# A change to a kernel

A Trainium2 kernel in raw Bass. Each change is traced through the code before it is run; then its result is given, and at the end why.

## The inputs

From the reference program:

~~~python
kernel_name = 'mk_xattn_seq_d4_seqx_r8_95a095'
~~~

The reference program's inputs, by name, type and shape:

~~~text
x: float32 [8, 128, 256]
ctx_2048: float32 [8, 128, 256]
mask_BxS2_bf1: bool [8, 128]
mask_BxS2_ik0: int32 [8, 128]
mask_1x1xSxS2_fc1: float32 [1, 1, 128, 128]
mask_Bx1xSxS2_ff1: float32 [8, 1, 128, 128]
L0_xattn_ln1_w: float32 [256]
L0_xattn_ln1_b: float32 [256]
L0_xattn_q_w: float32 [256, 256]
L0_xattn_q_b: float32 [256]
L0_xattn_k_w: float32 [256, 256]
L0_xattn_k_b: float32 [256]
L0_xattn_v_w: float32 [256, 256]
L0_xattn_v_b: float32 [256]
L0_xattn_cproj_w: float32 [256, 256]
L0_xattn_cproj_b: float32 [256]
L0_xattn_ln2_w: float32 [256]
L0_xattn_ln2_b: float32 [256]
L0_xattn_fc_w: float32 [256, 1024]
L0_xattn_fc_b: float32 [1024]
L0_xattn_proj_w: float32 [1024, 256]
L0_xattn_proj_b: float32 [256]
L1_xattn_q_w: float32 [256, 256]
L1_xattn_q_b: float32 [256]
L1_xattn_kv_w: float32 [256, 512]
L1_xattn_kv_b: float32 [512]
L1_xattn_out_w: float32 [256, 256]
L1_xattn_out_b: float32 [256]
L1_xattn_postnorm_w: float32 [256]
L1_xattn_mlp_w1: float32 [256, 1024]
L1_xattn_mlp_b1: float32 [1024]
L1_xattn_mlp_w2: float32 [1024, 256]
L1_xattn_mlp_b2: float32 [256]
L2_xattn_ln1_scale: float32 [256]
L2_xattn_ln1_offset: float32 [256]
L2_xattn_wq1: float32 [256, 2048]
L2_xattn_bq1: float32 [2048]
L2_xattn_wk1: float32 [256, 2048]
L2_xattn_bk1: float32 [2048]
L2_xattn_wv1: float32 [256, 2048]
L2_xattn_bv1: float32 [2048]
L2_xattn_wo1: float32 [2048, 256]
L2_xattn_bo1: float32 [256]
L2_xattn_bias_k1: float32 [1, 1, 16, 128]
L2_xattn_bias_v1: float32 [1, 1, 16, 128]
L2_xattn_ln2_scale: float32 [256]
L2_xattn_ln2_offset: float32 [256]
L2_xattn_wq2: float32 [256, 2048]
L2_xattn_bq2: float32 [2048]
L2_xattn_wk2: float32 [256, 2048]
L2_xattn_bk2: float32 [2048]
L2_xattn_wv2: float32 [256, 2048]
L2_xattn_bv2: float32 [2048]
L2_xattn_wo2: float32 [2048, 256]
L2_xattn_bo2: float32 [256]
L2_xattn_bias_k2: float32 [1, 1, 16, 128]
L2_xattn_bias_v2: float32 [1, 1, 16, 128]
L2_xattn_ln_mlp_scale: float32 [256]
L2_xattn_ln_mlp_offset: float32 [256]
L2_xattn_w_fc1: float32 [256, 1024]
L2_xattn_b_fc1: float32 [1024]
L2_xattn_w_fc2: float32 [1024, 256]
L2_xattn_b_fc2: float32 [256]
L3_xattn_ln1_s: float32 [256]
L3_xattn_ln1_b: float32 [256]
L3_xattn_w_qkv: float32 [256, 768]
L3_xattn_b_qkv: float32 [768]
L3_xattn_w_ao: float32 [256, 256]
L3_xattn_b_ao: float32 [256]
L3_xattn_ln2_s: float32 [256]
L3_xattn_ln2_b: float32 [256]
L3_xattn_w_q: float32 [256, 256]
L3_xattn_b_q: float32 [256]
L3_xattn_w_kv: float32 [256, 512]
L3_xattn_b_kv: float32 [512]
L3_xattn_w_co: float32 [256, 256]
L3_xattn_b_co: float32 [256]
L3_xattn_ln3_s: float32 [256]
L3_xattn_ln3_b: float32 [256]
L3_xattn_w1: float32 [256, 1024]
L3_xattn_b1: float32 [1024]
L3_xattn_w2: float32 [1024, 256]
L3_xattn_b2: float32 [256]
~~~

## The kernel

This version passes the check below. Parts that the changes do not touch are left out, as marked.

~~~python
import numpy as np
import concourse.bass as bass
from concourse import mybir
from concourse.alu_op_type import AluOpType as ALU
from contextlib import ExitStack, contextmanager
F32 = mybir.dt.float32
F32R = mybir.dt.float32r
ACT = mybir.ActivationFunctionType
AX = mybir.AxisListType
P = 128
B, S, D = 8, 128, 256
H, HD = 16, 16
HK = 128
F = 1024
G = 4
NG = B // G
NS = 2
SB = G // NS
T = SB * S
C = D // P
FC = F // P
HC = P // HD
BANK = 512
BIG = 3.4028234663852886e38
COLS = [("L0_ln1_w", 2), ("L0_ln1_b", 2), ("L0_q_b", 2), ("L0_k_b", 2), ("L0_v_b", 2), ("L0_ln2_w", 2),
# ... lines 26 to 32 left out
NCOL = sum(n for _, n in COLS)
ROWS = ["L0_cproj_b", "L0_proj_b", "L1_out_b", "L1_mlp_b2", "L2_bo1", "L2_bo2", "L2_b_fc2", "L3_b_ao", "L3_b_co",
        "L3_b2"]
WEIGHTS_A = [("L0_q_w", D, D), ("L0_k_w", D, D), ("L0_v_w", D, D), ("L0_cproj_w", D, D), ("L0_fc_w", D, F), ("L0_proj_w", F, D),
             ("L1_q_w", D, D), ("L1_k_w", D, D), ("L1_v_w", D, D), ("L1_out_w", D, D), ("L1_mlp_w1", D, F), ("L1_mlp_w2", F, D)]
WEIGHTS_C = [("L2_w_fc1", D, F), ("L2_w_fc2", F, D), ("L3_w_qkv", D, 3 * D), ("L3_w_ao", D, D), ("L3_w_q", D, D),
             ("L3_w_kv", D, 2 * D), ("L3_w_co", D, D), ("L3_w1", D, F), ("L3_w2", F, D)]
WEIGHT_COLS = sum(k // P * n for _, k, n in WEIGHTS_A)
assert WEIGHT_COLS == sum(k // P * n for _, k, n in WEIGHTS_C)
class Counter:
    def __init__(self, sem, base):
        self.sem, self.base, self.here = sem, base, 0
class Program:
    def __init__(self, nc, ctx, plan):
        self.nc, self.ctx, self.plan, self.found = nc, ctx, plan, {"seed": {}, "events": set()}
        self.engines = {"PE": nc.tensor, "ACT": nc.scalar, "DVE": nc.vector, "POOL": nc.gpsimd, "SP": nc.sync}
        self.counters, self.idle = {}, {}
        self.said = {}
        self.reached = {}
        self.turn, self.step = None, {}
        for name in ["PE", "ACT", "DVE", "POOL"] + list(plan.get("seed", {})):
            self.counter(name)
    def counter(self, name):
        if name not in self.counters:
            sem = self.ctx.enter_context(self.nc.semaphore(f"s_{name}"))
            seed = self.plan.get("seed", {}).get(name, 0)
            if seed:
                self.nc.sync.sem_inc(sem, seed)
            self.counters[name] = Counter(sem, seed)
        return self.counters[name]
    def say(self, name, instr, *events):
        c = self.counter(name)
        by = 1 if name in self.engines else 16
        instr.then_inc(c.sem, by)
        c.here += by
        for event in events:
            self.said[event] = (name, c.here, 0)
            self.found["events"].add(event)
        return instr
    def wait(self, engine, *events):
        most = {}
        for event in events:
            if event not in self.said:
                assert self.turn is None or event not in self.plan.get("events", ()), event
                continue
            name, value, back = self.said[event]
            value -= back * self.step.get(name, 0)
            most[name] = max(most.get(name, value), value)
        for name, value in most.items():
            if self.reached.get((engine, name), value - 1) >= value:
                continue
            self.reached[engine, name] = value
            c = self.counters[name]
            at = c.base + value
            if self.turn is not None and self.step.get(name, 0):
                at = self.turn * self.step[name] + at
            self.engines[engine].wait_ge(c.sem, at)
            if engine == "SP":
                self.wait_ahead(engine)
    def wait_ahead(self, engine):
        if self.turn is None:
            return
        if engine not in self.idle:
            self.idle[engine] = self.ctx.enter_context(self.nc.semaphore(f"idle_{engine}"))
        self.engines[engine].sem_inc(self.idle[engine], 1)
    def everyone(self, but=()):
        for name, c in self.counters.items():
            if name in but or not c.here:
                continue
            for engine in self.engines:
                if self.reached.get((engine, name), c.here - 1) < c.here:
                    self.engines[engine].wait_ge(c.sem, c.base + c.here)
        keep = {n for n in self.counters if n in but}
        self.said = {e: (n, v + 0, b) for e, (n, v, b) in self.said.items() if n in keep}
# ... lines 107 to 111 left out
    def loop(self, name, turns, but=()):
        self.everyone(but)
        plan = self.plan.get(name, {"step": {}, "said": {}})
        self.step = plan["step"]
        for event, (n, v) in plan["said"].items():
            self.said[event] = (n, v, 1)
        with self.nc.Fori(0, turns) as turn:
            self.turn = turn
            yield turn
        step = {n: c.here for n, c in self.counters.items() if c.here and n not in but}
        assert not self.plan or plan["step"] == step, (name, plan["step"], step)
        self.found[name] = {"step": step, "said": {e: (n, v) for e, (n, v, b) in self.said.items() if not b and n not in but}}
        for n, v in step.items():
            self.found["seed"][n] = max(self.found["seed"].get(n, 0), v)
            self.counters[n].base += (turns - 1) * v
        self.turn, self.step, self.reached = None, {}, {}
        self.said = {e: (n, v, 0) for e, (n, v, b) in self.said.items() if not b}
def staged(n, stages, at=None):
    for t in range(n + max(lag for lag, _ in stages)):
        if at and t in at:
            at[t]()
        for lag, stage in stages:
            if 0 <= t - lag < n:
                stage(t - lag)
def build(nc, ins, out, plan):
    with ExitStack() as ctx:
        p = Program(nc, ctx, plan)
        say, wait = p.say, p.wait
        pe, act, dve, pool, sp = nc.tensor, nc.scalar, nc.vector, nc.gpsimd, nc.sync
        def sb(name, shape, where=ctx, dtype=F32):
            return where.enter_context(nc.sbuf_tensor(name, shape, dtype))
        psum = ctx.enter_context(nc.psum_tensor("psum", [P, 8, BANK], F32))
        def bank(k):
            return psum[:, k, :]
        ident = sb("ident", [P, P])
        of_head = sb("of_head", [P, HC])
        cols = sb("cols", [P, NCOL])
        col_rows = sb("col_rows", [P, 2, P])
        rows = sb("rows", [P, len(ROWS), D])
        half = sb("half", [P, SB])
        weights = sb("weights", [P, WEIGHT_COLS])
        x_all = sb("x_all", [P, B, D])
        ctxT_all = sb("ctxT_all", [P, C, B * S])
        hT_all = sb("hT_all", [P, C, B * S])
        col, at = {}, 0
        for name, n in COLS:
            col[name] = cols[:, at:at + n]
            at += n
        def row(name):
            return rows[:, ROWS.index(name), :]
        for k in range(2):
            n = min(P, NCOL - k * P)
            say("dma_setup", sp.dma_start(col_rows[0:n, k, :], ins["cols"][k * P:k * P + n, :]), "cols loaded")
        w = {}
        def place_weights(table):
            at = 0
            for name, k, n in table:
                w[name] = weights[:, at:at + k // P * n].rearrange("p (c n) -> p c n", n=n)
                at += k // P * n
        pool.memset(half[:, :], -0.5)
        say("POOL", pool.memset(ident[:, :], 0.0), "ident cleared")
        say("POOL", pool.memset(of_head[:, :], 1.0), "of_head filled")
        wait("POOL", "ident cleared")
        say("POOL", pool.affine_select(out=ident[:, :], in_=ident[:, :], compare_op=ALU.not_equal, fill=1.0,
                                       base=0, pattern=[[-1, P]], channel_multiplier=1), "ident made")
        wait("POOL", "of_head filled")
        say("POOL", pool.affine_select(out=of_head[:, :], in_=of_head[:, :], compare_op=ALU.is_ge, fill=0.0, base=0,
                                       pattern=[[-HD, HC]], channel_multiplier=1), "of_head cut below")
        wait("POOL", "of_head cut below")
        say("POOL", pool.affine_select(out=of_head[:, :], in_=of_head[:, :], compare_op=ALU.is_ge, fill=0.0, base=HD - 1,
                                       pattern=[[HD, HC]], channel_multiplier=-1), "of_head made")
        wait("PE", "ident made")
        wait("PE", "cols loaded")
        for k in range(2):
            n = min(P, NCOL - k * P)
            say("PE", pe.transpose(bank(1)[:, k * P:k * P + n], col_rows[0:n, k, :], ident[0:n, 0:n]), "cols turned")
        wait("DVE", "cols turned")
        say("DVE", dve.tensor_copy(cols[:, :], bank(1)[:, 0:NCOL]), "cols made")
        wait("DVE", "cols made")
        scale16 = float(1.0 / np.sqrt(np.float32(HD)))
        scaleK = float(1.0 / np.sqrt(np.float32(HK)))
        scale_of = {"L0_q_b": scale16, "L1_q_b": 1.0 / HD, "L3_b_q": scale16, "L2_bq1": scaleK, "L2_bq2": scaleK}
        for name, scale in scale_of.items():
            dve.tensor_scalar(col[name], col[name], scale, None, ALU.mult)
        dve.tensor_scalar(col["L3_b_qkv"][:, 0:C], col["L3_b_qkv"][:, 0:C], scale16, None, ALU.mult)
        for j in "12":
            say("DVE", dve.tensor_tensor(col["L2_bk" + j], col["L2_bk" + j], col["L2_bias_k" + j], ALU.subtract), "cols made")
        lin = {"bank": 0, "engine": 0}
        def next_bank(of):
            lin["bank"] += 1
            return of[lin["bank"] % len(of)]
        def next_engine():
            lin["engine"] += 1
            return ("ACT", "DVE")[lin["engine"] % 2]
        ALL = tuple(range(8))
        UPPER = (4, 5, 6, 7)
        def affine(e, dst, src, scale, bias, *events):
            if e == "ACT":
                i = act.activation(dst, src, ACT.Identity, bias=0.0 if bias is None else bias,
                                   scale=1.0 if scale is None else scale)
            elif bias is None:
                i = dve.tensor_scalar(dst, src, 1.0 if scale is None else scale, None, ALU.mult)
            elif scale is None:
                i = dve.tensor_scalar(dst, src, bias, None, ALU.add)
            else:
                i = dve.tensor_scalar(dst, src, scale, bias, ALU.mult, ALU.add)
            say(e, i, *events)
        def norm(tag, x, batches, xn, st, rms=False):
            eps = 1e-6 if rms else 1e-5
            lo, hi = batches[0], batches[-1] + 1
            mean = st["mv"][:, lo:hi, 0]
            var = st["mv"][:, lo:hi, 1]
            wait("DVE", tag + "x ready")
            for b in batches:
                say("DVE", dve.bn_stats(st["bn"][:, 6 * b:6 * b + 6], x[:, b, :]), tag + "stats")
            wait("DVE", tag + "stats", tag + "ve read")
            p.wait_ahead("DVE")
            for b in batches:
                say("DVE", dve.bn_aggr(st["mv"][:, b, :], st["bn"][:, 6 * b:6 * b + 6]), tag + "moments")
            wait("DVE", tag + "moments")
            if rms:
                say("DVE", dve.tensor_tensor(st["ve"][:, lo:hi], mean, mean, ALU.mult), tag + "mean squared")
                wait("DVE", tag + "mean squared")
                say("DVE", dve.scalar_tensor_tensor(out=st["ve"][:, lo:hi], in0=st["ve"][:, lo:hi], scalar=eps, in1=var,
                                                    op0=ALU.add, op1=ALU.add), tag + "ve")
            else:
                say("DVE", dve.tensor_scalar(st["ve"][:, lo:hi], var, eps, None, ALU.add), tag + "ve")
            wait("POOL", tag + "ve")
            say("POOL", pool.tensor_tensor(st["rstd"][:, lo:hi], st["ve"][:, lo:hi], half[:, 0:hi - lo], ALU.pow),
                tag + "rstd", tag + "ve read")
            wait("DVE", tag + "rstd", tag + "xn turned")
            for b in batches:
                if rms:
                    i = dve.tensor_scalar(xn[:, b, :], x[:, b, :], st["rstd"][:, b:b + 1], None, ALU.mult)
                else:
                    i = dve.tensor_scalar(xn[:, b, :], x[:, b, :], st["mv"][:, b, 0:1], st["rstd"][:, b:b + 1],
                                          ALU.subtract, ALU.mult)
                say("DVE", i, tag + "xn ready", tag + "x normed")
        def to_features(src, ready, turned, dst, dst_ready, dst_free, scale=None, bias=None, banks=ALL, also=None,
                        engine=None):
            k = next_bank(banks)
            wait("PE", ready, f"bank {k} drained")
            for c in range(C):
                for b in range(SB):
                    i = pe.transpose(bank(k)[:, (c * SB + b) * P:(c * SB + b + 1) * P], src[:, b, c * P:(c + 1) * P], ident[:, :])
            say("PE", i, f"bank {k} filled", turned)
            e = engine or next_engine()
            wait(e, f"bank {k} filled", *dst_free)
            for c in range(C):
                affine(e, dst[:, c, :], bank(k)[:, c * T:(c + 1) * T], None if scale is None else scale[:, c:c + 1],
                       None if bias is None else bias[:, c:c + 1], dst_ready, f"bank {k} drained")
            if also is not None:
                affine(e, also, bank(k).rearrange("p (c t) -> p c t", c=C), None, None, f"bank {k} drained")
        def linear_features(wt, src, ready, used, n_out, drain, banks=ALL):
            for m in range(0, n_out, 2):
                k = next_bank(banks)
                wait("PE", ready, f"bank {k} drained")
                for n in range(2):
                    for c in range(C):
                        i = pe.matmul(bank(k)[:, n * T:(n + 1) * T], wt[:, c, (m + n) * P:(m + n + 1) * P], src[:, c, :],
                                      start=c == 0, stop=c == C - 1)
                say("PE", i, f"bank {k} filled", used)
                drain(m, k)
        def linear_tokens(wt, src, ready, used, banks=ALL):
            k = next_bank(banks)
            wait("PE", ready, f"bank {k} drained")
            for b in range(SB):
                for c in range(C):
                    i = pe.matmul(bank(k)[:, b * D:(b + 1) * D], src[:, c, b * P:(b + 1) * P], wt[:, c, :],
                                  start=c == 0, stop=c == C - 1)
            say("PE", i, f"bank {k} filled", used)
            return k
        class Stream:
            def __init__(self, t, where, n_src):
                def b(name, shape):
                    return sb(t + name, shape, where)
                self.t, self.n_src = t, n_src
                self.x, self.xb, self.xn = (b(n, [P, SB, D]) for n in ("x", "xb", "xn"))
                self.hT, self.cT, self.qT = (b(n, [P, C, T]) for n in ("hT", "cT", "qT"))
                self.kT = b("kT", [P, C, n_src, T])
                self.qm = b("qm", [P, C, HC, T])
                self.vaug = b("vaug", [P, n_src, SB, H, HD + 1])
                self.OT = b("OT", [P, SB, C, P])
                self.aT = self.qm[:, 0, :, :]
                self.on = b("on", [P, D])
                self.rec = b("rec", [P, H])
                self.st = {"bn": b("bn", [P, 6 * SB]), "mv": b("mv", [P, SB, 2]), "ve": b("ve", [P, SB]), "rstd": b("rstd", [P, SB])}
                say("POOL", pool.memset(self.vaug[:, :, :, :, HD:HD + 1], 1.0), "ones set")
            def norm(self, x=None, batches=range(SB), rms=False):
                norm(self.t, self.x if x is None else x, list(batches), self.xn, self.st, rms)
            def normed_features(self, scale, bias, banks=ALL):
                t = self.t
                to_features(self.xn, t + "xn ready", t + "xn turned", self.hT, t + "hT ready", [t + "hT used"], scale, bias, banks)
            def residual(self, name):
                t = self.t
                wait("POOL", t + "x ready", t + "xb used", t + "x normed")
                say("POOL", pool.tensor_tensor(self.xb[:, :, :], self.x[:, :, :],
                                               row(name).unsqueeze(1).to_broadcast([P, SB, D]), ALU.add), t + "xb ready", t + "x copied")
            def queries(self, wt, bias, scale, banks=ALL):
                t = self.t
                def drain(m, k):
                    wait("DVE", f"bank {k} filled", t + "qT used")
                    for n in range(2):
                        affine("DVE", self.qT[:, n, :], bank(k)[:, n * T:(n + 1) * T], scale, bias[:, n:n + 1],
                               t + "qT ready", f"bank {k} drained")
                    for n, e in enumerate(("ACT", "DVE")):
                        wait(e, t + "qT ready", t + "qm used", t + "aT used")
                        for j in range(HC):
                            affine(e, self.qm[:, n, j, :], self.qT[:, n, :], of_head[:, j:j + 1], None, t + f"qm {n} ready", t + "qT used")
                linear_features(wt, self.hT, t + "hT ready", t + "hT used", C, drain, banks)
            def keys(self, wt, bias, src, ready, used, s, banks=ALL):
                t = self.t
                def drain(m, k):
                    e = next_engine()
                    wait(e, f"bank {k} filled", t + "kT used")
                    for n in range(2):
                        affine(e, self.kT[:, n, s, :], bank(k)[:, n * T:(n + 1) * T], None, bias[:, n:n + 1], t + f"kT {s} ready",
                               f"bank {k} drained")
                linear_features(wt, src, ready, used, C, drain, banks)
            def values(self, wt, src, ready, used, s, banks=ALL):
                t = self.t
                k = linear_tokens(wt, src, ready, used, banks)
                wait("ACT", f"bank {k} filled", t + "vaug used")
                affine("ACT", self.vaug[:, s, :, :, 0:HD].rearrange("p b h d -> p (b h) d"),
                       bank(k).rearrange("p (g d) -> p g d", d=HD), None, None, t + "vaug ready", f"bank {k} drained")
            def mlp_up(self, w1, b1, func):
                t = self.t
                def drain(m, k):
                    wait("ACT", f"bank {k} filled", t + "aT used", t + "qm used")
                    for n in range(2):
                        say("ACT", act.activation(self.aT[:, m + n, :], bank(k)[:, n * T:(n + 1) * T], func,
                                                  bias=b1[:, m + n:m + n + 1]), t + "aT ready", f"bank {k} drained")
                linear_features(w1, self.hT, t + "hT ready", t + "hT used", FC, drain)
            def mlp_down(self, w2):
                t = self.t
                k = next_bank(ALL)
                wait("PE", t + "aT ready", f"bank {k} drained")
                for b in range(SB):
                    for c in range(FC):
                        i = pe.matmul(bank(k)[:, b * D:(b + 1) * D], self.aT[:, c, b * P:(b + 1) * P], w2[:, c, :],
                                      start=c == 0, stop=c == FC - 1)
                say("PE", i, f"bank {k} filled", t + "aT used")
                wait("DVE", f"bank {k} filled", t + "xb ready", t + "x copied", t + "x turned", t + "x stored")
                say("DVE", dve.tensor_tensor(self.x[:, :, :], bank(k).rearrange("p (b d) -> p b d", b=SB), self.xb[:, :, :],
                                             ALU.add), t + "x ready", t + "xb used", f"bank {k} drained")
        def attention(streams, sh, n_src, mask_stage, v_bias, w_out, into_xb, after, at):
            per = 8 // n_src
            nk = n_src * S
            n_batch = H // per
            units = [(s, b, k * per // HC, k * per % HC, k % 2) for s in streams for b in range(SB) for k in range(n_batch)]
            def drained(r):
                return f"bank {2 * r} drained", f"bank {2 * r + 1} drained"
            def scores(u):
                s, b, c, h0, r = units[u]
                wait("PE", s.t + f"qm {c} ready", *(s.t + f"kT {n} ready" for n in range(n_src)), *drained(r))
                both = psum[:, 2 * r:2 * r + 2, :].rearrange("p g k -> p (g k)")
                for n in range(per):
                    i = pe.matmul(both[:, n * nk:(n + 1) * nk], s.qm[:, c, h0 + n, b * S:(b + 1) * S],
                                  s.kT[:, c, 0:n_src, b * S:(b + 1) * S], start=True, stop=True)
                say("PE", i, f"banks {r} scored", s.t + "qm used", s.t + "kT used")
            def softmax(u):
# ... lines 373 to 376 left out
                sc = psum[:, 2 * r:2 * r + 2, :].rearrange("p g (h k) -> p (g h) k", k=nk)
                wait("DVE", f"banks {r} scored", f"tile {v} turned")
                mask_stage(s, b, sc, tv, per, nk, v, drained(r))
                mx = sh["max"][:, u % 2, 0:per]
                wait("DVE", f"tile {v} masked", f"max {u % 2} used")
                say("DVE", dve.tensor_reduce(mx, tv, AX.X, ALU.max), f"max {u % 2}")
                wait("POOL", f"max {u % 2}")
                say("POOL", pool.tensor_tensor(tv, tv, mx.unsqueeze(2).to_broadcast([P, per, nk]), ALU.subtract),
                    f"tile {v} shifted", f"max {u % 2} used")
                wait("ACT", f"tile {v} shifted")
                say("ACT", act.activation(tile[:, :], tile[:, :], ACT.Exp), f"tile {v} exp")
            def turn(u):
                v = u % len(sh["tiles"])
                for n in range(2):
                    wait("PE", f"tile {v} exp", f"bank {4 + n} drained")
                    for q in range(4):
                        i = pe.transpose(bank(4 + n)[:, q * P:(q + 1) * P], sh["tiles"][v][:, (4 * n + q) * P:(4 * n + q + 1) * P], ident[:, :])
                    say("PE", i, f"bank {4 + n} filled", f"tile {v} turned")
                    wait("ACT", f"bank {4 + n} filled", f"PT {u % 2} used")
                    say("ACT", act.copy(sh["PT"][:, u % 2, n, :], bank(4 + n)), f"PT {u % 2} {n} ready", f"bank {4 + n} drained")
# ... lines 397 to 408 left out
            def last(stage):
                return lambda u: stage(*units[u][0:2]) if u % n_batch == n_batch - 1 else None
            def divide(s, b):
                t = s.t
                ov = bank(6)[:, 0:H * 17].rearrange("p (h d) -> p h d", d=17)
                wait("DVE", "bank 6 filled", t + "on turned")
                say("DVE", dve.reciprocal(s.rec[:, :].unsqueeze(2), ov[:, :, 16:17]), t + "rec")
                wait("DVE", t + "rec")
                say("DVE", dve.tensor_tensor(s.on[:, :].rearrange("p (h d) -> p h d", d=HD), ov[:, :, 0:HD],
                                             s.rec[:, :].unsqueeze(2).to_broadcast([P, H, HD]), ALU.mult), t + "on ready", "bank 6 drained")
            def features(s, b):
                t = s.t
                wait("PE", t + "on ready", "bank 7 drained")
                for c in range(C):
                    i = pe.transpose(bank(7)[:, c * P:(c + 1) * P], s.on[:, c * P:(c + 1) * P], ident[:, :])
                say("PE", i, "bank 7 filled", t + "on turned")
                wait("DVE", "bank 7 filled", t + f"OT {b} used")
                for c in range(C):
                    affine("DVE", s.OT[:, b, c, :], bank(7)[:, c * P:(c + 1) * P], None, v_bias[:, c:c + 1], t + f"OT {b} ready", "bank 7 drained")
            def project(s, b):
                t = s.t
                wait("PE", t + f"OT {b} ready", "bank 7 drained")
                for c in range(C):
                    i = pe.matmul(bank(7)[:, 0:D], s.OT[:, b, c, :], w_out[:, c, :], start=c == 0, stop=c == C - 1)
                say("PE", i, "bank 7 filled", t + f"OT {b} used")
                wait("DVE", "bank 7 filled", t + "xb ready", *([] if into_xb else [t + "x copied", t + "x turned"]))
                say("DVE", dve.tensor_tensor((s.xb if into_xb else s.x)[:, b, :], bank(7)[:, 0:D], s.xb[:, b, :], ALU.add),
                    t + "x ready", t + "xb used", "bank 7 drained")
                after(s, b)
            staged(len(units), [(2, turn), (0, scores), (0, softmax), (3, weigh), (3, last(divide)), (4, last(features)),
                                (5, last(project))], at)
        def shared_buffers(where, t):
            return {"tiles": [sb(f"{t}tile{k}", [P, 2 * BANK], where) for k in range(3)],
                    "PT": sb(t + "PT", [P, 2, 2, BANK], where), "max": sb(t + "max", [P, 2, 8], where)}
        def block(streams, sh, project_in, n_src, mask_stage, v_bias, w_out, row_out, into_xb, rms, scale_bias, mlp):
            for s in streams:
                s.residual(row_out)
            project_in(streams[0], ALL)
            attention(streams, sh, n_src, mask_stage, v_bias, w_out, into_xb,
                      lambda s, b: s.norm(s.xb if into_xb else s.x, [b], rms), {2: lambda: project_in(streams[1], UPPER)})
            if mlp is not None:
                run_mlp(streams, scale_bias, *mlp)
        def run_mlp(streams, scale_bias, w1, b1, func, w2, row_out):
            first, second = streams
            for s in streams:
                s.residual(row_out)
            first.normed_features(*scale_bias)
            first.mlp_up(w1, b1, func)
            second.normed_features(*scale_bias)
            first.mlp_down(w2)
            second.mlp_up(w1, b1, func)
            second.mlp_down(w2)
        raw = {f"{n}{k}": sb(f"raw {n}{k}", [P, C, HK]) for n in "qk" for k in range(2)}
        raw["v"], raw["o"] = sb("raw v", [P, C, 2 * HK]), sb("raw o", [P, 2, D])
        def load_qk_weights(j, k, head):
            for n in "qk":
                wait("SP", f"w{n}{k} cut")
                say(f"dma_w{n}{k}", sp.dma_start(raw[f"{n}{k}"][:, :, :], ins[f"w{n}{j}"].rearrange("(c p) n -> p c n", p=P)[:, :, bass.ds(head * HK, HK)]),
                    f"w{n}{k} loaded")
        def load_first(j):
            load_qk_weights(j, 1, 0)
        with ExitStack() as scope:
            streams = [Stream(f"A{k} ", scope, 2) for k in range(NS)]
            sh = shared_buffers(scope, "A ")
            m0 = sb("m0", [P, B, S], scope)
            m1 = sb("m1", [P, B, 2, S], scope)
            m0_raw = sh["tiles"][0][:, 0:B * S // 4].bitcast(mybir.dt.uint8)
            m1_raw = sh["tiles"][1][:, :].bitcast(mybir.dt.int32)
            say("dma_setup2", sp.dma_start(m0_raw, ins["mask_bf1"].partition_broadcast(P)), "key masks loaded")
            say("dma_setup2", sp.dma_start(m1_raw, ins["mask_ik0"].partition_broadcast(P)), "key masks loaded")
            say("dma_setup2", sp.dma_start(rows[:, :, :].rearrange("p a b -> p (a b)"), ins["rows"].partition_broadcast(P)),
                "key masks loaded")
            place_weights(WEIGHTS_A)
            late, done = ("L0 attention weights", "L0 MLP weights", "L1 weights"), 0
            for counter, n in zip(late, (4, 6, len(WEIGHTS_A))):
                until = sum(k // P * cols_ for _, k, cols_ in WEIGHTS_A[:n])
                say(counter, act.dma_start(weights[:, done:until], ins["weights_a"][:, done:until]), counter)
                done = until
            say("POOL", pool.memset(m1[:, :, 1, :], 0.0), "m1 cleared")
            wait("DVE", "key masks loaded")
            dve.tensor_scalar(m0[:, :, :].rearrange("p b s -> p (b s)"), m0_raw, 0.0, -BIG, ALU.is_equal, ALU.mult)
            say("DVE", dve.tensor_scalar(m1[:, :, 0, :], m1_raw.rearrange("p (b s) -> p b s", b=B), 0.0, -BIG, ALU.is_equal,
                                         ALU.mult), "masks made")
            load_first(1)
            with p.loop("A", NG, but=late) as turn:
                for k, s in enumerate(streams):
                    wait("SP", s.t + "x ready", s.t + "x stored", s.t + "x copied", s.t + "x normed", s.t + "x turned", s.t + "xn turned")
                    for name, dst in (("x", s.x), ("ctx", s.xn)):
                        say(f"dma_{name}{k}", sp.dma_start(dst[:, :, :], ins[name].rearrange("b s d -> s b d")[:, bass.ds(turn * G + k * SB, SB), :]),
                            s.t + {"x": "x ready", "ctx": "ctx loaded"}[name])
                for k, s in enumerate(streams):
                    to_features(s.xn, s.t + "ctx loaded", s.t + "xn turned", s.cT, s.t + "cT ready", [s.t + "cT used"], engine="DVE",
                                also=ctxT_all[:, :, bass.ds(turn * G * S + k * T, T)])
                    s.norm()
                def key_mask(mask, n):
                    def stage(s, b, sc, tv, per, nk, v, drained):
                        i = turn * G + streams.index(s) * SB + b
                        mb = mask[:, bass.ds(i, 1), :].to_broadcast([P, per, nk])
                        say("DVE", dve.tensor_tensor(tv, sc, mb, ALU.add), f"tile {v} masked", *drained)
                    return stage
                def project_in0(s, banks):
                    t = s.t
                    wait("PE", "L0 attention weights")
                    s.normed_features(col["L0_ln1_w"], col["L0_ln1_b"], banks)
                    s.queries(w["L0_q_w"], col["L0_q_b"], scale16, banks)
                    s.keys(w["L0_k_w"], col["L0_k_b"], s.cT, t + "cT ready", t + "cT used", 0, banks)
                    s.values(w["L0_v_w"], s.cT, t + "cT ready", t + "cT used", 0, banks)
                block(streams, sh, project_in0, 1, key_mask(m0, 1), col["L0_v_b"], w["L0_cproj_w"], "L0_cproj_b", False, False,
                      None, None)
                wait("PE", "L0 MLP weights")
                run_mlp(streams, (col["L0_ln2_w"], col["L0_ln2_b"]), w["L0_fc_w"], col["L0_fc_b"], ACT.Gelu_apprx_tanh,
                        w["L0_proj_w"], "L0_proj_b")
                def project_in1(s, banks):
                    t = s.t
                    wait("PE", "L1 weights")
                    to_features(s.x, t + "x ready", t + "x turned", s.hT, t + "hT ready", [t + "hT used"], banks=banks)
                    s.queries(w["L1_q_w"], col["L1_q_b"], 1.0 / HD, banks)
                    for n, (src, name) in enumerate(((s.cT, "cT"), (s.hT, "hT"))):
                        s.keys(w["L1_k_w"], col["L1_k_b"], src, f"{t}{name} ready", f"{t}{name} used", n, banks)
                        s.values(w["L1_v_w"], src, f"{t}{name} ready", f"{t}{name} used", n, banks)
                block(streams, sh, project_in1, 2, key_mask(m1[:, :, :, :].rearrange("p b n s -> p b (n s)"), 2), col["L1_v_b"],
                      w["L1_out_w"], "L1_out_b", True, True, (col["L1_postnorm_w"], None),
                      (w["L1_mlp_w1"], col["L1_mlp_b1"], ACT.Gelu_apprx_tanh, w["L1_mlp_w2"], "L1_mlp_b2"))
                for k, s in enumerate(streams):
                    t = s.t
                    s.norm()
                    to_features(s.xn, t + "xn ready", t + "xn turned", hT_all[:, :, bass.ds(turn * G * S + k * T, T)], t + "hT_all", [],
                                col["L2_ln1_scale"], col["L2_ln1_offset"], engine="DVE")
                    wait("POOL", t + "x ready")
                    p.wait_ahead("POOL")
                    say("POOL", pool.tensor_tensor(x_all[:, bass.ds(turn * G + k * SB, SB), :], s.x[:, :, :],
                                                   row("L2_bo1").unsqueeze(1).to_broadcast([P, SB, D]), ALU.add), t + "x stored")
        p.everyone()
        place_weights(WEIGHTS_C)
        with ExitStack() as scope:
            NP_ = H // 2
            PIECE = WEIGHT_COLS // (NP_ - 2)
            def b2(name, shape):
                return sb(f"B {name}", shape, scope)
            def parts(name, shape):
                return [sb(f"B {name} {part}", shape, scope, F32R) for part in ("hi", "lo")]
            PASSES = ((0, 0), (0, 1), (1, 0))
# ... lines 551 to 556 left out
            PT = b2("PT", [P, 2, 2, BANK])
            OT = [parts(f"OT{k}", [P, B * S]) for k in range(2)]
# ... lines 559 to 564 left out
            xs, xn = ([t[:, n * SB * D:(n + 1) * SB * D].rearrange("p (b d) -> p b d", b=SB) for t in tiles] for n in range(2))
            def cut_all(src, dst, name):
                for c in range(C):
                    say("ACT", act.copy(dst[0][:, c, :], src[:, c, :]), f"{name} hi")
                    wait("DVE", f"{name} hi")
                    say("DVE", dve.tensor_tensor(dst[1][:, c, :], src[:, c, :], dst[0][:, c, :], ALU.subtract), f"{name} cut")
            def cut_weights(n):
                wait("POOL", f"w{n} loaded", f"{n} projected")
                p.wait_ahead("POOL")
                say("POOL", pool.tensor_copy(cut[n][0][:, :, :], raw[n][:, :, :]), f"w{n} hi")
                wait("POOL", f"w{n} hi")
                say("POOL", pool.tensor_tensor(cut[n][1][:, :, :], raw[n][:, :, :], cut[n][0][:, :, :], ALU.subtract), f"w{n} cut")
            def cross_attention(j):
                def load_qk_biases(k, head):
                    wait("POOL", f"q {k} ready", f"k {k} ready")
                    p.wait_ahead("POOL")
                    pool.tensor_copy(bcol[:, k, 0:1], col[f"L2_bq{j}"][:, bass.ds(head, 1)])
                    say("POOL", pool.tensor_copy(bcol[:, k, 1:2], col[f"L2_bk{j}"][:, bass.ds(head, 1)]), f"bias {k} ready")
                def load_v(turn):
                    wait("SP", "wv cut")
                    say("dma_wv", sp.dma_start(raw["v"][:, :, :], ins[f"wv{j}"].rearrange("(c p) n -> p c n", p=P)[:, :, bass.ds(turn * 2 * HK, 2 * HK)]),
                        "wv loaded")
                def load_o(turn):
                    wait("SP", "wo cut")
                    say("dma_wo", sp.dma_start(raw["o"][:, :, :], ins[f"wo{j}"].rearrange("(h p) n -> p h n", p=P)[:, bass.ds(turn * 2, 2), :]),
                        "wo loaded")
                def load_bias_v(turn):
                    wait("POOL", "OT 0 ready", "OT 1 ready")
                    p.wait_ahead("POOL")
                    say("POOL", pool.tensor_copy(bvcol[:, :], col[f"L2_bias_v{j}"][:, bass.ds(turn * 2, 2)]), "bias_v ready")
                def project(kind, k, slot, banks):
# ... lines 596 to 603 left out
                    e = {"q": "DVE", "k": "ACT"}[kind]
                    wait(e, f"bank {banks[0]} filled", f"bias {k} ready", f"head {slot} scored")
                    affine(e, dst[slot][:, :], psum[:, banks[0]:banks[0] + 2, :].rearrange("p a b -> p (a b)"),
                           scaleK if kind == "q" else None, bcol[:, k, 0:1] if kind == "q" else bcol[:, k, 1:2],
# ... lines 608 to 617 left out
                    say("DVE", dve.tensor_tensor(vv[:, 2 * n:2 * n + 2, :], bank(b_).rearrange("p (k d) -> p k d", k=2),
                                                 bv[:, bass.ds(turn * 2 * HK, 2 * HK)].unsqueeze(1).to_broadcast([P, 2, 2 * HK]), ALU.add),
                        f"bank {b_} drained", "v ready")
                def scores(h):
                    wait("PE", f"q {1 - h} ready", f"k {1 - h} ready", f"bank {2 * h} drained", f"bank {2 * h + 1} drained")
                    for b in range(B):
                        i = pe.matmul(bank(2 * h + b // 4)[:, (b % 4) * S:(b % 4 + 1) * S], qT[h][:, b * S:(b + 1) * S],
                                      kT[h][:, b * S:(b + 1) * S], start=True, stop=True)
                    say("PE", i, f"bank {2 * h} filled", f"head {h} scored")
                def exponentials(h):
# ... lines 628 to 631 left out
                    say("DVE", dve.tensor_reduce(mx, sc, AX.X, ALU.max), f"keys' max {h}")
                    wait("DVE", f"keys' max {h}")
                    say("DVE", dve.tensor_scalar(mx, mx, 0.0, None, ALU.max), f"max {h} ready")
                    wait("DVE", f"max {h} ready", f"tile {h} turned")
                    say("DVE", dve.tensor_tensor(tv, sc, mx.unsqueeze(2).to_broadcast([P, B, S]), ALU.subtract), f"tile {h} shifted",
                        f"bank {2 * h} drained", f"bank {2 * h + 1} drained")
# ... lines 638 to 640 left out
                def divide_by_sum(h):
                    own, total, rec = (st2[n][:, h, :] for n in ("own", "sum", "rec"))
                    tv = tiles[h][:, :].rearrange("p (b k) -> p b k", k=S)
                    wait("DVE", f"tile {h} exp")
                    say("DVE", dve.tensor_reduce(total, tv, AX.X, ALU.add), f"keys' sum {h}")
                    wait("DVE", f"keys' sum {h}")
                    say("DVE", dve.tensor_tensor(total, total, own, ALU.add), f"sum {h} ready")
                    wait("DVE", f"sum {h} ready", f"tile {h} divided")
                    say("DVE", dve.reciprocal(rec, total), f"rec {h} ready")
                    wait("POOL", f"rec {h} ready")
                    say("POOL", pool.tensor_tensor(tv, tv, rec.unsqueeze(2).to_broadcast([P, B, S]), ALU.mult), f"tile {h} divided")
                def turn_weights(h):
                    for n in range(2):
                        wait("PE", f"tile {h} divided", f"bank {4 + n} drained")
                        for k in range(4):
                            i = pe.transpose(bank(4 + n)[:, k * P:(k + 1) * P], tiles[h][:, (4 * n + k) * P:(4 * n + k + 1) * P], ident[:, :])
                        say("PE", i, f"bank {4 + n} filled", f"tile {h} turned")
                        wait("ACT", f"bank {4 + n} filled", f"v {h} weighed")
                        say("ACT", act.copy(PT[:, h, n, :], bank(4 + n)), f"PT {h} {n} ready", f"bank {4 + n} drained")
# ... lines 660 to 669 left out
                        say("DVE", dve.scalar_tensor_tensor(out=OT[h][1][:, n * BANK:(n + 1) * BANK], in0=bank(6 + n),
                                                            scalar=bvcol[:, h:h + 1], in1=OT[h][0][:, n * BANK:(n + 1) * BANK],
                                                            op0=ALU.add, op1=ALU.subtract), f"OT {h} ready", f"bank {6 + n} drained")
# ... lines 673 to 681 left out
                    say("DVE", dve.tensor_tensor(x_all[:, 2 * n:2 * n + 2, :], x_all[:, 2 * n:2 * n + 2, :],
                                                 bank(b_).rearrange("p (k d) -> p k d", k=2), ALU.add), f"x {n} added", f"bank {b_} drained")
                def pair(turn, first, last):
# ... lines 685 to 693 left out
                    if first:
                        wait("POOL", "bv loaded")
                        say("POOL", pool.tensor_tensor(bv[:, :], bv[:, :], PT[:, :, :, :].rearrange("p a b c -> p (a b c)"),
                                                       ALU.subtract), "bv made")
                        wait("DVE", "bv made")
                    cut_weights("v")
                    scores(0)
# ... lines 701 to 725 left out
                    weigh(1)
                say("dma_bv", sp.dma_start(bv[:, :], ins[f"bv{j}"].partition_broadcast(P)), "bv loaded")
                say("dma_bv", sp.dma_start(PT[:, :, :, :].rearrange("p a b c -> p (a b c)"), ins[f"bias_v{j}"].partition_broadcast(P)), "bv loaded")
                load_qk_biases(1, 0)
                cut_weights("q1")
                cut_weights("k1")
                cut_all(hT_all, hT, "q source")
                wait("PE", "q source cut")
                project("q", 1, 0, (0, 1))
                if j == 1:
                    cut_all(ctxT_all, cT, "k source")
                    wait("PE", "k source cut")
                project("k", 1, 0, (2, 3))
                pair(0, True, False)
                with p.loop(f"B{j}", NP_ - 2) as turn:
                    if j == 1:
                        say("weights C", sp.dma_start(weights[:, bass.ds(turn * PIECE, PIECE)], ins["weights_c"][:, bass.ds(turn * PIECE, PIECE)]))
                    pair(turn + 1, False, False)
                pair(NP_ - 1, False, True)
# ... lines 745 to 748 left out
            p.everyone()
            for n in range(B // SB):
                x_, t = xs[n % 2], f"N{n % 2} "
                wait("POOL", t + "x normed")
                say("POOL", pool.tensor_copy(x_[:, :, :], x_all[:, n * SB:(n + 1) * SB, :]), t + "x ready")
                pool.tensor_tensor(x_all[:, n * SB:(n + 1) * SB, :], x_all[:, n * SB:(n + 1) * SB, :],
                                   row("L2_bo2").unsqueeze(1).to_broadcast([P, SB, D]), ALU.add)
                norm(t, x_, list(range(SB)), xn[n % 2], norm_st[n % 2])
                to_features(xn[n % 2], t + "xn ready", t + "xn turned", hT_all[:, :, n * T:(n + 1) * T], t + "hT_all", [],
                            col["L2_ln2_scale"], col["L2_ln2_offset"])
            p.everyone()
            cross_attention(2)
        p.everyone()
        with ExitStack() as scope:
            streams = [Stream(f"C{k} ", scope, 1) for k in range(NS)]
            sh = shared_buffers(scope, "C ")
            ms = sb("ms", [P, 2, 1, S], scope)
            mc = sb("mc", [P, 2, B, S], scope)
            mg = sb("mg", [P, 2, G, S], scope)
            say("dma_masks", sp.dma_start(ms[:, 0, 0, :], ins["mask_fc1"]), "masks loaded")
            say("dma_masks", sp.dma_start(mc[:, 0, :, :], ins["mask_ff1"].rearrange("b q k -> q b k")), "masks loaded")
            wait("DVE", "masks loaded")
            for m in (ms, mc):
                say("DVE", dve.tensor_scalar(m[:, 1, :, :], m[:, 0, :, :], 10000.0, -10000.0, ALU.mult, ALU.add), "masks made")
            with p.loop("C", NG) as turn:
                for k, s in enumerate(streams):
                    t = s.t
                    wait("POOL", t + "x stored", t + "cT used")
                    p.wait_ahead("POOL")
                    say("POOL", pool.tensor_copy(s.x[:, :, :], x_all[:, bass.ds(turn * G + k * SB, SB), :]), t + "x ready")
                    say("POOL", pool.tensor_copy(s.cT[:, :, :], ctxT_all[:, :, bass.ds(turn * G * S + k * T, T)]), t + "cT ready")
                    s.norm()
                wait("POOL", "group mask used")
                p.wait_ahead("POOL")
                say("POOL", pool.tensor_copy(mg[:, :, :, :], mc[:, :, bass.ds(turn * G, G), :]), "group mask")
                run_mlp(streams, (col["L2_ln_mlp_scale"], col["L2_ln_mlp_offset"]), w["L2_w_fc1"], col["L2_b_fc1"], ACT.Gelu,
                        w["L2_w_fc2"], "L2_b_fc2")
                def float_mask(mask, which):
                    def stage(s, b, sc, tv, per, nk, v, drained):
                        i = which(streams.index(s) * SB + b)
                        wait("DVE", "group mask")
                        say("DVE", dve.tensor_tensor(tv, sc, mask[:, 0, i:i + 1, :].to_broadcast([P, per, S]), ALU.mult),
                            f"tile {v} multiplied", *drained)
                        wait("DVE", f"tile {v} multiplied")
                        say("DVE", dve.tensor_tensor(tv, tv, mask[:, 1, i:i + 1, :].to_broadcast([P, per, S]), ALU.add),
                            f"tile {v} masked", "group mask used")
                    return stage
                def project_self(s, banks):
                    wt, bq, t = w["L3_w_qkv"], col["L3_b_qkv"], s.t
                    s.normed_features(col["L3_ln1_s"], col["L3_ln1_b"], banks)
                    s.queries(wt[:, :, 0:D], bq[:, 0:2], scale16, banks)
                    s.keys(wt[:, :, D:2 * D], bq[:, 2:4], s.hT, t + "hT ready", t + "hT used", 0, banks)
                    s.values(wt[:, :, 2 * D:3 * D], s.hT, t + "hT ready", t + "hT used", 0, banks)
                def project_cross(s, banks):
                    wt, bk, t = w["L3_w_kv"], col["L3_b_kv"], s.t
                    s.normed_features(col["L3_ln2_s"], col["L3_ln2_b"], banks)
                    s.queries(w["L3_w_q"], col["L3_b_q"], scale16, banks)
                    s.keys(wt[:, :, 0:D], bk[:, 0:2], s.cT, t + "cT ready", t + "cT used", 0, banks)
                    s.values(wt[:, :, D:2 * D], s.cT, t + "cT ready", t + "cT used", 0, banks)
                for s in streams:
                    s.norm()
                block(streams, sh, project_self, 1, float_mask(ms, lambda i: 0), col["L3_b_qkv"][:, 4:6], w["L3_w_ao"],
                      "L3_b_ao", False, False, None, None)
                block(streams, sh, project_cross, 1, float_mask(mg, lambda i: i), col["L3_b_kv"][:, 2:4], w["L3_w_co"],
                      "L3_b_co", False, False, (col["L3_ln3_s"], col["L3_ln3_b"]),
                      (w["L3_w1"], col["L3_b1"], ACT.Gelu_apprx_tanh, w["L3_w2"], "L3_b2"))
                for k, s in enumerate(streams):
                    wait("SP", s.t + "x ready")
                    say(f"dma_out{k}", sp.dma_start(out.rearrange("b s d -> s b d")[:, bass.ds(turn * G + k * SB, SB), :], s.x[:, :, :]), s.t + "x stored")
        p.everyone()
        return p.found
INPUTS = {
    "x": (B, S, D), "ctx": (B, S, D), "mask_bf1": (B * S,), "mask_ik0": (B * S,), "mask_fc1": (S, S),
    "mask_ff1": (B, S, S), "cols": (NCOL, P), "rows": (len(ROWS) * D,),
    "bv1": (H * HK,), "bv2": (H * HK,), "bias_v1": (H * HK,), "bias_v2": (H * HK,),
    "wq1": (D, H * HK), "wk1": (D, H * HK), "wv1": (D, H * HK), "wo1": (H * HK, D),
    "wq2": (D, H * HK), "wk2": (D, H * HK), "wv2": (D, H * HK), "wo2": (H * HK, D),
    "weights_a": (P, WEIGHT_COLS), "weights_c": (P, WEIGHT_COLS),
}
INPUT_TYPES = {"mask_bf1": mybir.dt.uint8, "mask_ik0": mybir.dt.int32}
def declare_and_build(nc, plan):
    ins = {n: nc.dram_tensor(f"in_{n}", s, INPUT_TYPES.get(n, F32), kind="ExternalInput").ap() for n, s in INPUTS.items()}
    out = nc.dram_tensor("out_0", (B, S, D), F32, kind="ExternalOutput").ap()
    return build(nc, ins, out, plan)
# ... lines 833 to 858 left out
~~~

## The check

Each version is built for the chip and then run in the instruction-level simulator with its race detector on. The run must end, and the outputs must be finite and agree with the reference within bounds. A version can fail by a data race, a semaphore race, a deadlock, NaN or inf, wrong values, a read of memory that it has not written, or a refusal by the build. The simulator fills memory that was never written with NaN and refuses most reads of bytes that still belong to an earlier tile.

## Change 1, to the kernel above

~~~diff
--- before.py
+++ after.py
@@ -247,8 +247,7 @@
                     i = dve.tensor_scalar(xn[:, b, :], x[:, b, :], st["mv"][:, b, 0:1], st["rstd"][:, b:b + 1],
                                           ALU.subtract, ALU.mult)
                 say("DVE", i, tag + "xn ready", tag + "x normed")
-        def to_features(src, ready, turned, dst, dst_ready, dst_free, scale=None, bias=None, banks=ALL, also=None,
-                        engine=None):
+        def to_features(src, ready, turned, dst, dst_ready, dst_free, scale=None, bias=None, banks=ALL, engine=None):
             k = next_bank(banks)
             wait("PE", ready, f"bank {k} drained")
             for c in range(C):
@@ -260,8 +259,6 @@
             for c in range(C):
                 affine(e, dst[:, c, :], bank(k)[:, c * T:(c + 1) * T], None if scale is None else scale[:, c:c + 1],
                        None if bias is None else bias[:, c:c + 1], dst_ready, f"bank {k} drained")
-            if also is not None:
-                affine(e, also, bank(k).rearrange("p (c t) -> p c t", c=C), None, None, f"bank {k} drained")
         def linear_features(wt, src, ready, used, n_out, drain, banks=ALL):
             for m in range(0, n_out, 2):
                 k = next_bank(banks)
@@ -297,6 +294,12 @@
                 self.rec = b("rec", [P, H])
                 self.st = {"bn": b("bn", [P, 6 * SB]), "mv": b("mv", [P, SB, 2]), "ve": b("ve", [P, SB]), "rstd": b("rstd", [P, SB])}
                 say("POOL", pool.memset(self.vaug[:, :, :, :, HD:HD + 1], 1.0), "ones set")
+            def fetch(self, turn, k):
+                t = self.t
+                wait("POOL", t + "x stored", t + "x copied", t + "x normed", t + "x turned", t + "cT used")
+                p.wait_ahead("POOL")
+                say("POOL", pool.tensor_copy(self.x[:, :, :], x_all[:, bass.ds(turn * G + k * SB, SB), :]), t + "x ready")
+                say("POOL", pool.tensor_copy(self.cT[:, :, :], ctxT_all[:, :, bass.ds(turn * G * S + k * T, T)]), t + "cT ready")
             def norm(self, x=None, batches=range(SB), rms=False):
                 norm(self.t, self.x if x is None else x, list(batches), self.xn, self.st, rms)
             def normed_features(self, scale, bias, banks=ALL):
@@ -474,16 +477,22 @@
             m1 = sb("m1", [P, B, 2, S], scope)
             m0_raw = sh["tiles"][0][:, 0:B * S // 4].bitcast(mybir.dt.uint8)
             m1_raw = sh["tiles"][1][:, :].bitcast(mybir.dt.int32)
-            say("dma_setup2", sp.dma_start(m0_raw, ins["mask_bf1"].partition_broadcast(P)), "key masks loaded")
-            say("dma_setup2", sp.dma_start(m1_raw, ins["mask_ik0"].partition_broadcast(P)), "key masks loaded")
-            say("dma_setup2", sp.dma_start(rows[:, :, :].rearrange("p a b -> p (a b)"), ins["rows"].partition_broadcast(P)),
-                "key masks loaded")
             place_weights(WEIGHTS_A)
+            ctx_raw = hT_all[:, :, :].rearrange("p c t -> p (c t)").rearrange("p (b d) -> p b d", b=B)
+            say("dma_ctx", sp.dma_start(ctx_raw, ins["ctx"].rearrange("b s d -> s b d")), "ctx loaded")
+            say("dma_x", sp.dma_start(x_all[:, :, :], ins["x"].rearrange("b s d -> s b d")), "x loaded")
             late, done = ("L0 attention weights", "L0 MLP weights", "L1 weights"), 0
             for counter, n in zip(late, (4, 6, len(WEIGHTS_A))):
                 until = sum(k // P * cols_ for _, k, cols_ in WEIGHTS_A[:n])
-                say(counter, act.dma_start(weights[:, done:until], ins["weights_a"][:, done:until]), counter)
+                say(counter, sp.dma_start(weights[:, done:until], ins["weights_a"][:, done:until]), counter)
                 done = until
+                if n == 4:
+                    say("dma_setup2", sp.dma_start(m0_raw, ins["mask_bf1"].partition_broadcast(P)), "key masks loaded")
+                    say("dma_setup2", sp.dma_start(m1_raw, ins["mask_ik0"].partition_broadcast(P)), "key masks loaded")
+                    say("dma_setup2", sp.dma_start(rows[:, :, :].rearrange("p a b -> p (a b)"), ins["rows"].partition_broadcast(P)),
+                        "key masks loaded")
+            for n in range(B // SB):
+                to_features(ctx_raw[:, n * SB:(n + 1) * SB, :], "ctx loaded", "ctx turned", ctxT_all[:, :, n * T:(n + 1) * T], "ctxT ready", [])
             say("POOL", pool.memset(m1[:, :, 1, :], 0.0), "m1 cleared")
             wait("DVE", "key masks loaded")
             dve.tensor_scalar(m0[:, :, :].rearrange("p b s -> p (b s)"), m0_raw, 0.0, -BIG, ALU.is_equal, ALU.mult)
@@ -492,13 +501,7 @@
             load_first(1)
             with p.loop("A", NG, but=late) as turn:
                 for k, s in enumerate(streams):
-                    wait("SP", s.t + "x ready", s.t + "x stored", s.t + "x copied", s.t + "x normed", s.t + "x turned", s.t + "xn turned")
-                    for name, dst in (("x", s.x), ("ctx", s.xn)):
-                        say(f"dma_{name}{k}", sp.dma_start(dst[:, :, :], ins[name].rearrange("b s d -> s b d")[:, bass.ds(turn * G + k * SB, SB), :]),
-                            s.t + {"x": "x ready", "ctx": "ctx loaded"}[name])
-                for k, s in enumerate(streams):
-                    to_features(s.xn, s.t + "ctx loaded", s.t + "xn turned", s.cT, s.t + "cT ready", [s.t + "cT used"], engine="DVE",
-                                also=ctxT_all[:, :, bass.ds(turn * G * S + k * T, T)])
+                    s.fetch(turn, k)
                     s.norm()
                 def key_mask(mask, n):
                     def stage(s, b, sc, tv, per, nk, v, drained):
@@ -772,11 +775,7 @@
                 say("DVE", dve.tensor_scalar(m[:, 1, :, :], m[:, 0, :, :], 10000.0, -10000.0, ALU.mult, ALU.add), "masks made")
             with p.loop("C", NG) as turn:
                 for k, s in enumerate(streams):
-                    t = s.t
-                    wait("POOL", t + "x stored", t + "cT used")
-                    p.wait_ahead("POOL")
-                    say("POOL", pool.tensor_copy(s.x[:, :, :], x_all[:, bass.ds(turn * G + k * SB, SB), :]), t + "x ready")
-                    say("POOL", pool.tensor_copy(s.cT[:, :, :], ctxT_all[:, :, bass.ds(turn * G * S + k * T, T)]), t + "cT ready")
+                    s.fetch(turn, k)
                     s.norm()
                 wait("POOL", "group mask used")
                 p.wait_ahead("POOL")
~~~

### Trace

1. The hunks in order.
   (a) `to_features` loses `also` and its extra drain from `bank(k)`.
   (b) `Stream.fetch` is new: POOL copies `x_all` to `self.x` and `ctxT_all` to `self.cT`, behind five waits.
   (c) Setup of scope A: `ctx` goes by DMA into `ctx_raw`, a view of `hT_all`, on counter `dma_ctx`. `x` goes into `x_all` on `dma_x`. The weight loads move from `act` to `sp`, and the three `dma_setup2` loads go behind the first of them. Four `to_features` calls ahead of the loop turn `ctx_raw` into `ctxT_all`, using PSUM banks from `next_bank(ALL)`.
   (d) Loop A drops the SP waits, the x/ctx loads and the ctx transpose, and calls `s.fetch(turn, k)`.
   (e) Loop C replaces its inline copies by `s.fetch(turn, k)`.

2. Hunk (a). The only caller that passed `also=` was the ctx call of loop A, which hunk (d) removes. The other printed calls use `banks=` or `engine=` as keywords. `bank k drained` is still said by both `affine` calls. This closes.

3. Hunk (c), shapes. `hT_all` is `[P, C, B*S]` = 2 × 1024 = 2048 floats per partition, and `b d` with b = 8 gives d = 256, also 2048. The DMA source `b s d -> s b d` is [128, 8, 256]. For n = 0 the source is batches 0–1, for n = 3 batches 6–7. The destination columns are 0:256 up to 768:1024. The bank takes (c*SB+b+1)*P ≤ 512 columns, which is one bank. Column c*T + b*P agrees with `dst[:, c, :]` in token order. No new buffer is allocated, so space is unchanged.

4. Hunk (c), who writes `ctx_raw` before PE reads it: `say("dma_ctx", ..., "ctx loaded")`, and `to_features` does `wait("PE", ready, ...)` with `ready = "ctx loaded"`, value 16. One DMA is on that counter, so 16 means all of it landed. `ident` was waited by PE earlier with `wait("PE", "ident made")`. The SBUF inputs are ordered.

5. Hunk (c), the PSUM banks. `lin = {"bank": 0, "engine": 0}`, and `next_bank` increments before indexing: `of[lin["bank"] % len(of)]`. Between `lin` and the new calls there are only definitions, `Stream` constructors, `shared_buffers`, DMAs and `place_weights`; none calls `next_bank`. The four calls therefore take banks 1, 2, 3 and 4. The engines are DVE, ACT, DVE, ACT.

   Is bank 1 free? Setup uses it: `pe.transpose(bank(1)[:, k * P:k * P + n], ...)` says "cols turned", then `wait("DVE", "cols turned")` and `dve.tensor_copy(cols[:, :], bank(1)[:, 0:NCOL])` says "cols made". That read belongs to DVE. The first new call makes PE write all 512 columns of bank 1 after `wait("PE", "ctx loaded", "bank 1 drained")`.

6. Does that wait cover the DVE read? "bank 1 drained" has been said by nobody: the setup copy says only "cols made". In `wait`, an event not in `self.said` meets `assert self.turn is None or ...`, which passes because the loop has not begun, then `continue`. What remains is a wait on `dma_ctx` ≥ 16. Could that order the DVE copy indirectly? The ctx DMA is issued by `sp`, and on SP before it come only `dma_setup` DMAs and seed `sem_inc`s, with no wait on DVE. PE's earlier waits are "ident made" (POOL) and "cols loaded" (DMA). None of them follows the DVE copy.

   So PE's transposes into bank 1 and DVE's read of columns 0:NCOL have no order between them. The 1 MiB load makes the DVE copy likely to finish first in time, but that is no semaphore edge.

7. Was this closed before the change? The first `next_bank` use sat inside loop A. `loop` begins with `self.everyone(but)`, whose printed lines make each engine wait on every raised counter that is not in `but`, so PE waited on DVE's count, including "cols made". The new calls stand ahead of that barrier. The Trainium skill's PSUM page says that a TensorE write and a VectorE read in the same bank and quadrant at one time collide, with no arbitration, so a guard is needed here.

8. Banks 2, 3 and 4 have no earlier user in setup. The first drain on DVE waits "bank 1 filled"; the ACT drains wait for theirs. "ctxT ready" is waited by no one by name, but `everyone` before the loop makes POOL wait on ACT's and DVE's counts, ahead of `fetch`.

9. "x loaded" also has no waiter by name. `dma_x` is not in `late`, so the printed part of `everyone` makes POOL wait 16 on it before the first `fetch`. Lines 107 to 111, the rest of that region, are left out, but the waits themselves are printed. This closes.

10. The moved DMAs: `late` counters still reach 16 each, and PE waits on them by name in the loop. `dma_setup2` reaches 48, and DVE waits "key masks loaded" at 48 before reading the masks. `rows` is waited through `everyone`.

11. Hunk (d), loop A. Turn 0, k = 0 copies batches 0–1 of `x_all`; turn 1 copies batches 4–7 over k = 0, 1. The end of each turn overwrites `x_all[turn * G + k * SB]` with x plus `L2_bo1`, the slices already fetched, while turn 1 reads other ones. `hT_all` slices are overwritten by DVE inside the loop, after PE's read of `ctx_raw`, which `everyone` orders. Old readers of `self.x` are the norm ("x normed"), the residual ("x copied"), the transposes ("x turned") and the store ("x stored"), all waited. `cT` readers say "cT used", waited. `xn` is no longer filled by DMA, and `norm` itself waits "xn turned" before writing it.

12. Hunk (e), loop C. "x turned" is never said for the C streams, so it is skipped, and the assertion concerns only events in the plan. "x stored" still covers the output DMA. The added waits only tighten the order.

13. Weighing: the copies, shapes and counters close. One fault stands on every schedule as an absent edge: PE's first ctx transpose into bank 1 against DVE's `cols` copy out of bank 1. Values would probably be right, so the race detector is what should stop this version, during setup before loop A. The forecast is a data race on PSUM bank 1.

Verdict before the run: it fails with a data race (chance of passing: 8 in 100).

### Result

The version failed with a data race.

~~~text
PsumBankConflict: PSUM bank conflict (core 0): PE WRITE(psum) and the earlier DVE READ(psum) both use PSUM bank 1, partitions 0-31, and nothing orders them: the earlier instruction is DVE instruction #1 and engine PE is only synchronized with DVE instructions through #0.
Prior Instruction I-80 : DVE TensorCopy wait:S[s_PE]>=160 out=[dt.float32@cols_set:[[218, 128], [1, 218]]] in=[dt.float32@psum_set+512:[[4096, 128], [1, 218]]]  update:S[s_DVE]++1
Current Instruction I-101 :  PE Matmult wait:S[s_dma_ctx]>=16 out=[dt.float32@psum_set+512:[[4096, 128], [1, 128]]] in=[dt.float32@ident_set:[[128, 128], [1, 128]], dt.float32@hT_all_set:[[2048, 128], [1, 128]]] start_tensor_calc=True stop_tensor_calc=True is_transpose=True tile_size=(128, 128) tile_position=(0, 0) 
~~~

## Trying a fix

Step 6 of the trace found this fault: PE instruction I-101, waiting only for `s_dma_ctx` at 16, writes bank 1 while DVE instruction I-80, the `cols` copy of 218 columns, has nothing ordering it first. The copy must announce `bank 1 drained`, the event that `to_features` already awaits.

~~~diff
--- before.py
+++ after.py
@@ -187,5 +187,5 @@
             say("PE", pe.transpose(bank(1)[:, k * P:k * P + n], col_rows[0:n, k, :], ident[0:n, 0:n]), "cols turned")
         wait("DVE", "cols turned")
-        say("DVE", dve.tensor_copy(cols[:, :], bank(1)[:, 0:NCOL]), "cols made")
+        say("DVE", dve.tensor_copy(cols[:, :], bank(1)[:, 0:NCOL]), "cols made", "bank 1 drained")
         wait("DVE", "cols made")
         scale16 = float(1.0 / np.sqrt(np.float32(HD)))
~~~

The first context transpose now waits for the DVE count of the `cols` copy, so bank 1 is free on every schedule. No increment is added, so the counts stay as they are, and the copy depends only on earlier PE transposes, so no cycle arises. Banks 2, 3 and 4 had no earlier user. The remaining risk is a second fault behind the first, in the `fetch` of loop A or in left-out lines; the printed waits appear to cover it. Chance of passing: 85 in 100.

The patched version passed the check.

The run confirms that one more event on the `cols` copy is enough for the simulator's race detector, and that the outputs agree with the reference; the patched version was not run on a chip. The patch cures the fault: PE now waits for that copy. It gives up only the overlap of the two accesses to bank 1 and keeps the whole change. The hunks ran only together, so none is proven alone.

## Why change 1 failed

The deciding rule is that two engines may not use one PSUM bank and quadrant at once; it comes from the message and the Trainium skill's PSUM page. Before the change, the `everyone` call that opens loop A stood between the `cols` copy and the first use of `next_bank`. On a chip the overlap is possible, though the 1 MiB load may give the copy time to end first; that was not run.

The trace in hindsight. The forecast of the trace was right, and steps 5 to 7 decided it. A side claim of step 2 is false: not every other printed call passes `banks` or `engine` by keyword. `normed_features` passes `banks` by position, and the call with `L2_ln2_scale` passes neither. Both still work, because `banks` stands ahead of the removed `also` in the parameter list. For the doubts of steps 8 to 12, the patched version gives a simulator result: banks 2 to 4, "x loaded", the late weights and the `fetch` calls in loops A and C all stand unchanged there, and it passed. Step 9 touched left-out lines 107 to 111 but rested on the printed waits of `everyone`. The guess in step 13 that values would be right was not tested for the failing version, whose run ended in the race.

To carry over. When work that rotates through PSUM banks is moved ahead of a barrier, list which banks setup code used directly, and check that the new writer is ordered after the last use of each, by an event that has been said or by another chain of waits; here there was no such chain, and the unsaid event was skipped silently.
